# A change to a kernel

A Trainium2 kernel in raw Bass. Each change is traced through the code before it is run; then its result is given, and at the end why.

## The inputs

From the reference program:

~~~python
kernel_name = 'mk_gnn_ffn_d4_gnn_r16_9f5d5f'
~~~

The reference program's inputs, by name, type and shape:

~~~text
x: float32 [625, 768]
src: int32 [10000]
dst: int32 [10000]
edge_type_3: int32 [10000]
node_type_3: int32 [625]
L0_gnn_t: float32 []
L0_gnn_W1: float32 [768, 1536]
L0_gnn_b1: float32 [1536]
L0_gnn_bn_gamma: float32 [1536]
L0_gnn_bn_beta: float32 [1536]
L0_gnn_bn_mean: float32 [1536]
L0_gnn_bn_var: float32 [1536]
L0_gnn_W2: float32 [1536, 768]
L0_gnn_b2: float32 [768]
L0_ffn_gate_w: float32 [8, 768]
L0_ffn_w1: float32 [8, 768, 192]
L0_ffn_b1: float32 [8, 192]
L0_ffn_w2: float32 [8, 192, 768]
L0_ffn_b2: float32 [8, 768]
L1_gnn_W1: float32 [768, 768]
L1_gnn_b1: float32 [768]
L1_gnn_W2: float32 [768, 768]
L1_gnn_b2: float32 [768]
L1_ffn_router_w: float32 [8, 768]
L1_ffn_w1: float32 [8, 128, 768]
L1_ffn_w2: float32 [8, 768, 128]
L2_gnn_W1: float32 [1024, 768]
L2_gnn_att_src1: float32 [8, 128]
L2_gnn_att_dst1: float32 [8, 128]
L2_gnn_b1: float32 [1024]
L2_gnn_W2: float32 [768, 1024]
L2_gnn_att_src2: float32 [1, 768]
L2_gnn_att_dst2: float32 [1, 768]
L2_gnn_b2: float32 [768]
L2_ffn_slot_params: float32 [768, 8, 4]
L2_ffn_scale: float32 []
L2_ffn_W_down: float32 [8, 768, 96]
L2_ffn_b_down: float32 [8, 96]
L2_ffn_W_up: float32 [8, 96, 768]
L2_ffn_b_up: float32 [8, 768]
L3_gnn_node_emb: float32 [3, 128]
L3_gnn_w_rel1: float32 [3, 896, 896]
L3_gnn_w_root1: float32 [896, 896]
L3_gnn_b1: float32 [896]
L3_gnn_w_rel2: float32 [3, 896, 768]
L3_gnn_w_root2: float32 [896, 768]
L3_gnn_b2: float32 [768]
L3_gnn_w_rel3: float32 [3, 768, 768]
L3_gnn_w_root3: float32 [768, 768]
L3_gnn_b3: float32 [768]
L3_ffn_gate_w: float32 [8, 768]
L3_ffn_w1: float32 [8, 768, 192]
L3_ffn_b1: float32 [8, 192]
L3_ffn_w2: float32 [8, 192, 768]
L3_ffn_b2: float32 [8, 768]
~~~

## The kernel

This version passes the check below. Parts that the changes do not touch are left out, as marked.

~~~python
import numpy as np
import concourse.bass as bass
import concourse.mybir as mybir
from concourse.alu_op_type import AluOpType as ALU
from contextlib import ExitStack
f32, f32r = mybir.dt.float32, mybir.dt.float32r
bf16, i16, i32, u32 = mybir.dt.bfloat16, mybir.dt.int16, mybir.dt.int32, mybir.dt.uint32
ACT = mybir.ActivationFunctionType
AX = mybir.AxisListType
P = 128
NODES, D = 625, 768
NT, TN = 5, 125
NP = NODES + 1
CH = [(0, 314), (314, 312)]
KD = D // P
EDGES = 10000
ET = EDGES // TN
HALF = NP // 2
FRACTION = 2.0 ** -12
SPAN_TILES = (28, 28, 24)
SPANS = len(SPAN_TILES)
SPAN_FIRST = tuple(sum(SPAN_TILES[:i]) for i in range(SPANS))
OFFSET = 0.4375
# ... lines 24 to 29 stand in the diff
K1 = D1 // P
RELS = 3
# ... lines 32 to 41 left out
LN_EPS = 1e-5
# ... lines 43 to 45 left out
DOWN = {
# ... lines 47 to 51 left out
def down_units(key):
    k, _, chunks, per = DOWN[key]
# ... lines 54 to 60 left out
FIRST_UNIT, at = {}, 0
for kind, key in SEQ_A + SEQ_B + SEQ_C:
# ... lines 63 to 67 left out
COLS, at = {}, 0
# ... lines 69 to 78 left out
def plan_groups():
# ... lines 80 to 82 left out
    def add(label, idx, sem, value):
        where[label, idx] = len(groups)
        groups.append((sem, value))
        closing.append((label, idx))
    def turned_behind(label, sem, following, first=0, between=None):
# ... lines 88 to 91 left out
        for n in range(NT):
            add(label, NT + n, sem, first + NT + n + 1)
# ... lines 94 to 101 left out
    def several(label, n, sem, first=0, per=1):
        for i in range(n):
            add(label, i, sem, first + (i + 1) * per)
    def sweep(label, before_last=()):
        for i in range(SPANS * NT):
# ... lines 107 to 113 stand in the diff
        for j in range(jobs + lag):
            if j < jobs:
# ... lines 116 to 178 left out
    several("f2_combineT", 2, "f2_combineT_read")
    several("f2_tilde", 1, "f2_tilde_read")
    several("f2_hidden", 1, "f2_hidden_read")
# ... lines 182 to 194 stand in the diff
            several(f"{key}_agg{r}", 2 * k, f"{key}_low", 2 * k * r)
            if key == "g3c" and r == RELS - 1:
# ... lines 197 to 202 left out
def families():
    table = {}
    def family(kind, totals):
        base = 0
        for layer, total in totals:
            table[layer + "_" + kind] = (kind, base)
            base += total
    def each(layers, total):
        return [(s, total) for s in layers.split()]
# ... lines 212 to 214 left out
    for kind in ("aggregated", "centre"):
# ... lines 216 to 229 left out
    for kind, n in (("routed", 1), ("routerT_read", 2), ("shifted", 1), ("exp", 1), ("probs", 1), ("combine", 4),
                    ("cT_pad", 1), ("combineT", NT), ("cpad_clear", 1)):
        family(kind, each("f0 f1 f3", n))
    family("bias_full", [("g0", 16), ("f0", 64), ("g1", 16), ("g1b", 16), ("g2", 16), ("f2", 16), ("g3a", 16),
# ... lines 234 to 249 stand in the diff
        family(kind, [("g2p", HEADS * NT), ("g2q", NT)])
    family("asT_read", [("g2p", 8), ("g2q", 2)])
    for kind, n in (("uvT_read", 4), ("uv", 2), ("pads", 2)):
# ... lines 253 to 255 left out
def network(nc, x_in, edges_in, wa, wb, wc, cols_in, bias_in, rows_in, att_in, scalars_in, w_down_in,
            w_up_in, emb_in, types_in, out):
    ctx = ExitStack()
    with ctx:
        sems = {}
        def S(event):
            name = FAMILY.get(event, (event, 0))[0]
            if name not in sems:
                sems[name] = ctx.enter_context(nc.semaphore(name))
            return sems[name]
        def E(event, count):
            return S(event), count + FAMILY.get(event, (event, 0))[1]
# ... lines 268 to 271 left out
        def up32(n):
            return -(-n // 32) * 32
# ... lines 274 to 279 left out
        def at_(name, shape, dt, off):
            return nc.alloc_sbuf_tensor_at(name, shape, dt, offset=off)
# ... lines 282 to 284 left out
        XT = region(2 * up32(K1 * NP * 4) + 64)
        HT = region(2 * 12 * NP * 4)
        NM = region(2 * NT * D1 * 4)
        xt_lo_off = XT + up32(K1 * NP * 4)
# ... lines 289 to 291 left out
        nm_hi = at_("nm_hi", [TN, NT, D1], f32r, NM)
        nm_lo = at_("nm_lo", [TN, NT, D1], f32r, NM + NT * D1 * 4)
# ... lines 294 to 300 left out
        acc = at_("acc", [TN, NT, D1], f32, HT)
        rel = at_("rel", [TN, RELS, NT, NP], f32r, HT + 17920)
        OH = HT + 17920 + up32(RELS * NT * NP * 4)
        assert OH <= NM
        OSLOTS = 4
# ... lines 306 to 322 left out
        adj = new("adj", [TN, NT, NP], f32r)
# ... lines 324 to 327 left out
        bias = at_("bias", [P, D1], f32, bias_off)
        bias8 = at_("bias8", [P, D], f32, bias_off)
        TSLOTS = 6
        tmp_off = region(TSLOTS * CH[0][1] * 4)
        tmp = at_("tmp", [P, TSLOTS, CH[0][1]], f32, tmp_off)
        iota = new("iota", [TN, NP], i16)
# ... lines 334 to 351 left out
        edge = new("edge", [TN, 3, ET])
# ... lines 353 to 355 left out
        def sm(n):
            a = used_small[0]
            used_small[0] += n
            assert used_small[0] <= SMALL
            return small[:, a:a + n]
        stats, moments, rstd = sm(NT * 12), sm(NT * 2), sm(NT)
        t_col, slot_scale, tiny, rounder, unrounder = (sm(1) for _ in range(5))
# ... lines 363 to 366 left out
        logit8, prob8, hot8, top8, idx8f = (sm(NT * 8) for _ in range(5))
        sum8, run8 = sm(NT), sm(8)
        unfraction, t_eps, centre = sm(1), sm(1), sm(NT)
# ... lines 370 to 376 stand in the diff
        emb = at_("emb", [RELS, TYPE_DIM], f32, tmp_off + 3200)
        asT = at_("asT", [2, NP], f32, gat_small)
        uT = at_("uT", [HEADS, NP], f32, gat_small + up32(NP * 4))
# ... lines 380 to 404 left out
        slot_out = f2_new("slot_out", [SLOTS, D])
        col_peak, col_sum = f2_new("col_peak", [TN, NT]), f2_new("col_sum", [TN, NT])
# ... lines 407 to 422 stand in the diff
        banks = [ctx.enter_context(nc.psum_tensor(f"bank{b}", [P, 512], f32)) for b in range(8)]
# ... lines 424 to 429 stand in the diff
        def await_group(engine, label, i):
            engine.wait_ge(*E("group_closed", CLOSED[label, i] + 1))
        def f(ap):
            return ap.bitcast(f32)
# ... lines 434 to 446 left out
        def _(sp):
# ... lines 448 to 529 left out
        def _(act):
# ... lines 531 to 549 left out
            def normal_rows(s):
                for n in range(NT + TURN_LAG):
                    if n < NT:
                        act.wait_ge(*E(s + "_aggregated", n + 1))
                        act.activation(rstd[0:TN, n:n + 1], moments[0:TN, 2 * n + 1:2 * n + 2], ACT.Sqrt,
                                       bias=ln_eps[0:TN]).then_inc(S(s + "_std"), 1)
                        act.wait_ge(*E(s + "_centre", n + 1))
                        act.activation(rows_of[s][:, n], x[0:TN, n], ACT.Identity, bias=centre[0:TN, n:n + 1],
                                       scale=rstd[0:TN, n:n + 1]).then_inc(S(s + "_xn"), 1)
# ... lines 559 to 563 left out
            def nodes_high(full, width, src, high, before=0):
                for n in range(NT):
                    act.wait_ge(*E(full, before + n + 1))
                    act.activation(nm_hi[:, n, 0:width], src[:, n, 0:width], ACT.Copy).then_inc(S(high), 1)
# ... lines 568 to 573 left out
            def counts(label, target, span):
                for s in range(NT):
# ... lines 576 to 587 stand in the diff
                    act.wait_ge(*E(label + "_rounded", s + 1))
                    act.activation(target[:, s, 0:HALF], rounded[:, s], ACT.Identity, bias=unrounder[0:TN]
# ... lines 590 to 597 stand in the diff
                for j in range(jobs + TSLOTS - 1):
                    if j < jobs:
# ... lines 600 to 602 left out
                        if j >= TSLOTS:
                            act.wait_ge(*E(s + "_low", j - TSLOTS + 1))
# ... lines 605 to 789 left out
            act.dma_start(node_type_i[:], types_in.to_broadcast([RELS, NODES])).then_inc(S("types_loaded"), 16)
# ... lines 791 to 802 left out
            fill_bias("g3a_bias_full", 4, D1)
# ... lines 804 to 816 stand in the diff
                if key == "g3a":
# ... lines 818 to 827 left out
        def _(dve):
            done = [0]
            def link(ins):
                done[0] += 1
                ins.then_inc(S("dve_step"), 1)
                dve.wait_ge(*E("dve_step", done[0]))
            TT, TS, STT = dve.tensor_tensor, dve.tensor_scalar, dve.scalar_tensor_tensor
            def node_stats(n, c):
                return dve.bn_stats(stats[0:TN, 12 * n + 6 * c:12 * n + 6 * c + 6], x[0:TN, n, c * 384:(c + 1) * 384])
            def layer_norm(s, dst, measured=False, factor=None):
                if not measured:
                    for n in range(NT):
                        for c in range(2):
                            last = node_stats(n, c)
                    link(last)
                for n in range(NT):
                    last = dve.bn_aggr(moments[0:TN, 2 * n:2 * n + 2], stats[0:TN, 12 * n:12 * n + 12])
                link(last)
                TS(rstd[0:TN], moments[0:TN].rearrange("p (n k) -> p n k", k=2)[:, :, 1], LN_EPS, None, ALU.add
                   ).then_inc(S(s + "_var"), 1)
                dve.wait_ge(*E(s + "_std", 1))
                link(dve.reciprocal(rstd[0:TN], rstd[0:TN]))
                if factor is not None:
                    link(TT(rstd[0:TN], rstd[0:TN], factor[0:TN], ALU.mult))
                for n in range(NT):
                    TS(dst(n), x[0:TN, n], moments[0:TN, 2 * n:2 * n + 1], rstd[0:TN, n:n + 1], ALU.subtract, ALU.mult
                       ).then_inc(S(s + "_xn"), 1)
# ... lines 855 to 893 left out
            def clear_pad(name):
                dve.memset(f(xT_hi[:, :, NODES:NP]), 0.0).then_inc(S(name), 1)
                dve.memset(f(xT_lo[:, :, NODES:NP]), 0.0).then_inc(S(name), 1)
            def xT_low_half(label, k):
                clear_pad(label + "_pad")
                for i in range(2 * NT):
# ... lines 900 to 902 left out
                    TT(xT_lo[:, a:b, at], bank(label, i)[:, 0:(b - a) * TN].rearrange("p (k n) -> p k n", n=TN),
                       f(xT_hi[:, a:b, at]), ALU.subtract).then_inc(S(label + "_low"), 1)
            def nodes_low(width, src, high, low):
                for n in range(NT):
# ... lines 907 to 923 stand in the diff
                    TS(dst_hot[0:TN, k], iota[:, 0:HALF + 1], dst_place[:, t:t + 1], dst_adds[:, t:t + 1],
                       ALU.is_equal, ALU.mult).then_inc(S(label + "_hot"), 1)
                def settle(label, target, span):
                    for s in range(NT):
# ... lines 928 to 989 stand in the diff
                    ft, (c0, cn) = i // 2, CH[i % 2]
                    dve.wait_ge(*E(key + "_high", first + i + 1))
                    TT(xT_lo[:, ft, c0:c0 + cn], bank(label, i)[:, 0:cn], f(xT_hi[:, ft, c0:c0 + cn]), ALU.subtract
                       ).then_inc(S(key + "_low"), 1)
            def add_to_nodes(s, label, factor=None, between=None, tile=None):
# ... lines 995 to 1101 left out
            def clear_before(s, event, count):
                dve.wait_ge(*E(event, count))
                dve.memset(cpad[:], 0.0).then_inc(S(s + "_cpad_clear"), 1)
                dve.memset(f(cT[:, NODES:NP]), 0.0).then_inc(S(s + "_cT_pad"), 1)
                clear_pad(s + "_xT_pad")
            def expert_layer(s, tiles, tile=None):
# ... lines 1108 to 1114 left out
                    clear_pad("g2_xT_pad")
                add_to_nodes(s, s + "_down", tile=tile)
# ... lines 1117 to 1128 stand in the diff
            TS(sign, is_low, -2.0, 1.0, ALU.mult, ALU.add)
            def products(n):
                dve.wait_ge(*E("g0_exp", n + 1))
                STT(msg[:, n], msg[:, n], 1e-7, e_full[n % 2][:], ALU.add, ALU.mult).then_inc(S("g0_num_full"), 1)
                dve.wait_ge(*E("g0_exp_high", n + 1))
                TT(e_lo[:, n], e_full[n % 2][:], f(e_hi[:, n]), ALU.subtract).then_inc(S("g0_exp_low"), 1)
            def messages(span, q):
# ... lines 1136 to 1164 left out
                elif (span, q) == (2, 0):
# ... lines 1166 to 1168 left out
                    await_group(dve, "g0_maxB", 0)
                    STT(peak_all[0:TN, 1:2], bank("g0_maxB", 0)[0:TN, 0:1], -1.0, t_eps[0:TN], ALU.mult, ALU.add
# ... lines 1171 to 1177 stand in the diff
                TT(nm_lo[:, n, 0:D], msg[:, n], f(nm_hi[:, n, 0:D]), ALU.subtract).then_inc(S("g0_num_low"), 1)
            def columns():
                dve.wait_ge(*E("gates_high", 1))
                TT(gates[:, :, 1], cols[:, COLS["f0_gate"][0]:COLS["f3_gate"][1]].rearrange("p (k e) -> p k e", e=EXPERTS),
                   f(gates[:, :, 0]), ALU.subtract).then_inc(S("gates_split"), 1)
# ... lines 1183 to 1188 left out
            await_group(dve, "A", SPANS * NT - 1)
            dve.memset(f(xT_hi[:, :, NODES:NP]), 0.0).then_inc(S("g0_xT_pad"), 1)
# ... lines 1191 to 1193 left out
            for j in range(2 * KD + 1):
                if j < 2 * KD:
                    (c0, cn), ft = CH[j // KD], j % KD
                    at, T, R = slice(c0, c0 + cn), tmp[:, j % 2, 0:cn], tmp[:, 2 + j % 2, 0:cn]
# ... lines 1198 to 1453 left out
            TS(logitsT[:, 0:NODES], logitsT[:, 0:NODES], row_sum[:], None, ALU.mult).then_inc(S("f2_dispatchT"), 1)
            await_group(dve, "f2_dispatch", 0)
            dve.tensor_copy(dispatch[:].rearrange("p n s -> p (n s)"), bank("f2_dispatch", 0)[0:TN, 0:NT * SLOTS]
                            ).then_inc(S("f2_dispatch_read"), 1)
            for i, (a, b) in enumerate(((0, 4), (4, NT))):
# ... lines 1459 to 1482 stand in the diff
               ).then_inc(S("f2_hidden_read"), 1)
            for n in range(NT):
                await_group(dve, "g3_emb", n)
                dve.tensor_copy(acc[:, n, D:D1], bank("g3_emb", n)[0:TN, 0:TYPE_DIM]).then_inc(S("g3_emb_low"), 1)
            for c in range(2):
# ... lines 1488 to 1501 stand in the diff
                TS(inv, bank("g3_deg", r)[0:TN, 0:2 * NT].rearrange("p (n k) -> p n k", k=2)[:, :, 0], 1.0, None,
                   ALU.max).then_inc(S("g3_deg_read"), 1)
                dve.wait_ge(*E("g3_deg_read", r + 1))
# ... lines 1505 to 1511 stand in the diff
                    at = slice(n * TN, (n + 1) * TN)
                    dve.wait_ge(*E(key + "_hT_high", i + 1))
# ... lines 1514 to 1529 stand in the diff
                dve.wait_ge(*E(key + "_bias_full", 16))
                for i in range(2 * NT):
                    n, c = i % NT, i // NT
                    at = slice(c * width, (c + 1) * width)
# ... lines 1534 to 1539 stand in the diff
                    messages_low(key, f"{key}_agg{r}", k, 2 * k * r)
                    dve.wait_ge(*E(key + "_acc", 2 * NT * (r + 1)))
                    for i in range(2 * NT):
# ... lines 1543 to 1545 left out
                        STT(acc[:, n, at], bank(f"{key}_rel{r}", i)[0:TN, 0:width],
                            rel_inv[0:TN, r * NT + n:r * NT + n + 1], acc[:, n, at], ALU.mult, ALU.add
                            ).then_inc(S(key + "_acc"), 1)
                        if r == RELS - 1:
                            dve.wait_ge(*E(key + "_acc", 2 * NT * (r + 1) + i + 1))
                            if key != "g3c":
                                TS(acc[:, n, at], acc[:, n, at], 0.0, None, ALU.max
                                   ).then_inc(S({"g3a": "g3b", "g3b": "g3c"}[key] + "_nodes"), 1)
# ... lines 1554 to 1565 left out
        def _(pe):
            def open_bank(label, i):
                g = WHERE[label, i]
                if g >= 8:
                    pe.wait_ge(*E(*GROUPS[g - 8]))
                return banks[g % 8]
            closed = [0]
            def close(ins, label, i):
                assert CLOSED[label, i] == closed[0], (label, i)
                closed[0] += 1
                ins.then_inc(S("group_closed"), 1)
# ... lines 1577 to 1660 left out
            def of_rel(r):
                return lambda s, c0, cn: rel[:, r, s, c0:c0 + cn]
            def count_edges(label, before_last=None):
                def step(span, t, k, first=False, last_tile=False):
                    pe.wait_ge(*E(label + "_hot", t * 2 + (2 + 2 * SPAN_FIRST[span])))
                    rows = slice(0, TN + 1 if first else TN)
                    for s in range(NT):
                        if first:
                            open_bank(label, span * NT + s)
                        ins = pe.matmul(bank(label, span * NT + s)[0:TN, 0:HALF + 1],
                                        src_hot[rows, k, s * TN:(s + 1) * TN], dst_hot[rows, k],
                                        start=first, stop=last_tile)
                        if last_tile:
                            close(ins, label, span * NT + s)
                    if not last_tile:
                        ins.then_inc(S(label + "_hot_used"), 1)
                for span, tiles in enumerate(SPAN_TILES):
                    if span == SPANS - 1 and before_last:
                        before_last()
                    for t in range(OSLOTS):
                        step(span, t, t, first=t == 0)
                    with pe.Fori(1, tiles // OSLOTS - 1) as q:
                        for k in range(OSLOTS):
                            step(span, q * OSLOTS + k, k)
                    for k in range(OSLOTS):
                        step(span, tiles - OSLOTS + k, k, last_tile=k == OSLOTS - 1)
            def degrees(label, i, counts_of):
                dst = open_bank(label, i)
                for n in range(NT):
                    for s in range(NT):
                        last = pe.matmul(dst[0:TN, 2 * n:2 * n + 2], counts_of(s, n * TN, TN), ones_r[0:TN, 0:2],
                                         start=s == 0, stop=s == NT - 1)
                close(last, label, i)
# ... lines 1694 to 1970 left out
            for c in range(2):
                for n in range(NT):
# ... lines 1973 to 1993 stand in the diff
                        degrees("g3_deg", r, of_rel(r))
                    gather(f"{key}_agg{r}", k, of_rel(r), key + "_nodes", lambda j, s: s + 1 if j == 0 else 0)
                    first = 2 * k * r
                    down(key, f"{key}_rel{r}", xT_hi, xT_lo,
                         lambda t: pe.wait_ge(*E(key + "_low", first + 2 * t + 2)), feed=r + 1,
# ... lines 1999 to 2011 left out
def laid_out(i):
# ... lines 2013 to 2015 left out
    def tiles(v):
# ... lines 2017 to 2023 left out
    for key, n in feeds.items():
# ... lines 2025 to 2071 left out
~~~

## The check

Each version is built for the chip and then run in the instruction-level simulator with its race detector on. The run must end, and the outputs must be finite and agree with the reference within bounds. A version can fail by a data race, a semaphore race, a deadlock, NaN or inf, wrong values, a read of memory that it has not written, or a refusal by the build. The simulator fills memory that was never written with NaN and refuses most reads of bytes that still belong to an earlier tile.

## Change 1, to the kernel above

~~~diff
--- before.py
+++ after.py
@@ -24,6 +24,20 @@
 assert sum(SPAN_TILES) == ET and SPANS == 3 and SPAN_TILES[-1] // 4 > 5
 assert max(SPAN_TILES) * TN < 4096 and max(SPAN_TILES) * TN * FRACTION - OFFSET < 0.5
 ROUNDER = 1.5 * 2.0 ** 23
+R_SLOTS = 8
+R_WIDE = 456
+R_NARROW = NP - R_WIDE
+R_BANKS = ((0, 1, True), (0, 3, False), (1, 2, True), (2, 3, True), (3, 4, True), (3, 5, False), (4, 5, True))
+R_STAGGER = (0, 1, 3, 4, 6, 7, 9)
+R_ENDS = (20, 49)
+R_RANKS = len(R_BANKS)
+R_DRAINS = SPANS * R_RANKS
+def r_first(p, r):
+    return R_ENDS[p - 1] + R_STAGGER[r] + 1 if p else 0
+def r_last(p, r):
+    return R_ENDS[p] + R_STAGGER[r] if p < SPANS - 1 else ET - 1
+assert 3 * R_NARROW <= 512 and all((r_last(p, r) - r_first(p, r) + 1) * TN * FRACTION - OFFSET < 0.5
+                                   for p in range(SPANS) for r in range(R_RANKS))
 LASTS = (SPANS - 1) * 5
 TYPE_DIM = 128
 D1 = D + TYPE_DIM
@@ -107,7 +121,7 @@
             if i == LASTS:
                 for group in before_last:
                     add(*group)
-            add(label, i, label + "_counted", i + 1)
+            add(label, i, label + "_settled", i + 1)
     def ffn(f, tiles):
         several(f + "_routerT", 2, f + "_routerT_read")
         jobs, lag = 2 * tiles, EXPERT_LAG
@@ -182,13 +196,12 @@
     several("g3_emb", NT, "g3_emb_low")
     several("f2_up", 2, "f2_up_read")
     several("f2_down", 2 * NT, "f2_x")
-    for r in range(RELS - 1):
-        sweep(f"R{r}")
+    several("R", R_DRAINS, "R_taken")
     for key, k in (("g3a", K1), ("g3b", K1), ("g3c", KD)):
         several(key + "_hT", 2 * NT, key + "_hT_low")
+        several(key + "_root", 2 * NT, key + "_acc", 0)
         if key == "g3a":
             several("g3_deg", RELS - 1, "g3_deg_read")
-        several(key + "_root", 2 * NT, key + "_acc", 0)
         for r in range(RELS):
             if key == "g3a" and r == RELS - 1:
                 add("g3_deg", r, "g3_deg_read", r + 1)
@@ -234,16 +247,12 @@
                          ("g3b", 16), ("g3c", 16), ("f3", 64)])
     family("rows_clear", each("f0 f3", 1))
     family("rows_split", each("f0 f3", 3))
-    family("hot", each("A R0 R1", 2 * ET))
-    family("hot_used", each("A R0 R1", ET - SPANS))
-    for kind in ("rounded", "counted"):
-        family(kind, each("A R0 R1", SPANS * NT))
-    family("whole", each("A R0 R1", NT))
-    family("whole_added", each("A R0 R1", LASTS))
-    family("fraction_added", each("A R0 R1", LASTS))
-    family("counts_ready", each("A R0 R1", NT))
     family("nodes", each("g3b g3c", 2 * NT))
     family("acc", each("g3a g3b g3c", 2 * NT * FEEDS))
+    for kind, a, r in (("hot", 2 * ET, 2 * ET), ("hot_used", ET - SPANS, ET - SPANS), ("rounded", SPANS * NT, R_DRAINS),
+                       ("whole", NT, R_RANKS), ("settled", SPANS * NT, R_DRAINS), ("counts_ready", NT, R_RANKS),
+                       ("fraction", LASTS, R_RANKS)):
+        family(kind, [("A", a), ("R", r)])
     for kind, n in (("asB_read", 2), ("max_done", NT), ("uvB_read", 4), ("shift", NT), ("leaky", NT), ):
         family(kind, [("g2p", n * HEADS), ("g2q", n)])
     for kind in ("powers", "prob"):
@@ -370,7 +379,7 @@
         is_low, sign, ln_eps = sm(1), sm(1), sm(1)
         sel8 = sm(SLOTS)
         a_src, a_dst, a_src5, a_max = (sm(NT * 8) for _ in range(4))
-        no_edge, slot_sum = sm(NT), sm(KD * 4)
+        no_edge, slot_sum, unoffset = sm(NT), sm(KD * 4), sm(1)
         a_part = sm(NT * 4)
         rstd_1 = a_part[:, 0:NT]
         idx8 = new("idx8", [P, NT * 8], u32)
@@ -407,16 +416,21 @@
         row_peak, row_sum = f2_new("row_peak", [SLOTS, 1]), f2_new("row_sum", [SLOTS, 1])
         f2_junk = f2_new("f2_junk", [TN, D])
         node_type_i = at_("node_type_i", [RELS, NODES], i32, tmp_off)
-        types = at_("types", [TN, ET], f32, xt_lo_off + 6400)
-        src_plus = at_("src_plus", [TN, ET], f32, xt_lo_off + 6400 + 320)
-        rel_source = at_("rel_source", [TN, RELS - 1, ET], f32, xt_lo_off + 6400 + 640)
+        r_src = at_("r_src", [P, R_SLOTS, NODES], bf16, XT)
+        r_dst = at_("r_dst", [P, R_SLOTS, NP], bf16, XT + up32(R_SLOTS * NODES * 2))
+        r_fraction = at_("r_fraction", [TN, 2 + NT * NP], f32, HT + 17920 + NT * NP * 4 - 8)[:, 2:].rearrange(
+            "p (n k) -> p n k", n=NT)
+        r_value = at_("r_value", [TN, 2, ET], f32, xt_lo_off + up32(KD * NP * 4) + 1024)
+        r_zeros = at_("r_zeros", [P, 3 * R_NARROW], bf16, XT + up32(R_SLOTS * NODES * 2) + up32(R_SLOTS * NP * 2))
+        r_taken = at_("r_taken", [TN, R_RANKS, 512], f32, HT + 42976)
+        r_rounded = at_("r_rounded", [TN, 3, 512], f32, tmp_off)
+        assert 42976 + R_RANKS * 2048 <= 2 * 12 * NP * 4 and 3 * 2048 <= TSLOTS * CH[0][1] * 4
         rounded = at_("rounded", [TN, NT, HALF], f32, tmp_off)
         assert NT * HALF * 4 <= TSLOTS * CH[0][1] * 4
         parts_off = XT + up32(OSLOTS * (NODES + 2 * HALF) * 2) + 704
         fraction_parts = at_("fraction_parts", [TN, NT, HALF], f32, up32(parts_off))
         assert up32(parts_off) + NT * HALF * 4 <= xt_lo_off
-        fraction_sums = {"A": at_("fraction_sums_A", [TN, NT, HALF], f32, HT + 52224),
-                         "R": at_("fraction_sums_R", [TN, NT, HALF], f32, xt_lo_off)}
+        fraction_sums = at_("fraction_sums", [TN, NT, HALF], f32, HT + 52224)
         dst_place = at_("dst_place", [TN, ET], f32, XT + up32(OSLOTS * (NODES + 2 * HALF) * 2) + 64)
         dst_adds = at_("dst_adds", [TN, ET], f32, XT + up32(OSLOTS * (NODES + 2 * HALF) * 2) + 64 + 320)
         type_hot = at_("type_hot", [RELS, NODES], f32, tmp_off + 3712)
@@ -424,6 +438,14 @@
         block = ctx.enter_context(nc.Block())
         def bank(label, i):
             return banks[WHERE[label, i] % 8]
+        def r_view(buffer, d):
+            s0, s1, wide = R_BANKS[d % R_RANKS]
+            if wide:
+                return buffer[0:TN, 0:R_WIDE]
+            return buffer[0:TN, 0:(s1 - s0) * R_NARROW].rearrange("p (s n) -> p s n", n=R_NARROW)
+        def r_target(counts, d):
+            s0, s1, wide = R_BANKS[d % R_RANKS]
+            return counts[:, s0, 0:R_WIDE] if wide else counts[:, s0:s1, R_WIDE:NP]
         def col(name, i=None):
             a, b = COLS[name]
             return cols[:, a:b] if i is None else cols[:, a + i:a + i + 1]
@@ -576,12 +598,10 @@
                     i = span * NT + s
                     await_group(act, label, i)
                     if span == 1:
-                        act.wait_ge(*E(label + "_counted", s + 1))
+                        act.wait_ge(*E(label + "_settled", s + 1))
                         act.wait_ge(*E(label + "_whole", s + 1))
                     elif span > 1:
                         act.wait_ge(*E(label + "_whole_added", i - 2 * NT + 1))
-                    elif label == "R1":
-                        act.wait_ge(*E("R0_whole_added", LASTS - NT + s + 1))
                     act.activation(rounded[:, s], bank(label, i)[0:TN, 0:HALF], ACT.Identity,
                                    bias=rounder[0:TN]).then_inc(S(label + "_rounded"), 1)
                 for s in range(NT if span == 0 else 0):
@@ -590,8 +610,8 @@
                                    ).then_inc(S(label + "_whole"), 1)
             def second_half(label, target):
                 for s in range(NT):
-                    act.wait_ge(*E(label + "_fraction_added", LASTS - NT + s + 1))
-                    act.activation(target[:, s, HALF:NP], fraction_sums[label[0]][:, s], ACT.Identity,
+                    act.wait_ge(*E(label + "_fraction", LASTS - NT + s + 1))
+                    act.activation(target[:, s, HALF:NP], fraction_sums[:, s], ACT.Identity,
                                    bias=unfraction[0:TN], scale=-1 / FRACTION).then_inc(S(label + "_counts_ready"), 1)
             def hidden(s, tiles, func, scale_bias, full):
                 jobs = 2 * tiles
@@ -804,13 +824,41 @@
             root_of_variance("g3")
             act.wait_ge(*E("g3_emb_low", NT))
             nodes_high("g3_xn", D1, acc, "g3a_nodes_high")
-            for r in range(RELS - 1):
-                for span in range(SPANS):
-                    counts(f"R{r}", rel[:, r], span)
-                second_half(f"R{r}", rel[:, r])
+            def take(d):
+                await_group(act, "R", d)
+                if d >= R_RANKS:
+                    act.wait_ge(*E("R_settled", d - R_RANKS + 1))
+                act.activation(r_view(r_taken[:, d % R_RANKS], d), r_view(bank("R", d), d), ACT.Identity,
+                               bias=unoffset[0:TN]).then_inc(S("R_taken"), 1)
+            def round_taken(d):
+                act.wait_ge(*E("R_taken", d + 1))
+                if d >= 3:
+                    act.wait_ge(*E("R_settled", d - 2))
+                act.activation(r_view(r_rounded[:, d % 3], d), r_view(r_taken[:, d % R_RANKS], d), ACT.Identity,
+                               bias=rounder[0:TN]).then_inc(S("R_rounded"), 1)
+            for d in range(R_DRAINS - R_RANKS):
+                take(d)
+                round_taken(d)
+                if d < R_RANKS:
+                    act.wait_ge(*E("R_rounded", d + 1))
+                    act.activation(r_target(rel[:, 0], d), r_view(r_rounded[:, d % 3], d), ACT.Identity, bias=unrounder[0:TN]
+                                   ).then_inc(S("R_whole"), 1)
+            for d in range(R_DRAINS - R_RANKS, R_DRAINS):
+                take(d)
+            def last_counts():
+                for d in range(R_DRAINS - R_RANKS, R_DRAINS + 2):
+                    if d < R_DRAINS:
+                        round_taken(d)
+                    if d >= R_DRAINS - R_RANKS + 2:
+                        i = d - 2
+                        act.wait_ge(*E("R_fraction", i - 2 * R_RANKS + 1))
+                        act.activation(r_target(rel[:, 1], i), r_target(r_fraction, i), ACT.Identity, bias=unfraction[0:TN],
+                                       scale=-1 / FRACTION).then_inc(S("R_counts_ready"), 1)
             for key, k, full in (("g3a", K1, "g3_xn"), ("g3b", K1, "g3b_nodes"), ("g3c", KD, "g3c_nodes")):
                 xT_high(key + "_hT", k)
-                if key != "g3a":
+                if key == "g3a":
+                    last_counts()
+                else:
                     nodes_high(full, k * P, acc, key + "_nodes_high", NT)
                 for r in range(RELS):
                     messages_high(key, f"{key}_agg{r}", k)
@@ -907,17 +955,17 @@
                     dve.wait_ge(*E(high, n + 1))
                     TT(nm_lo[:, n, 0:width], src[:, n, 0:width], f(nm_hi[:, n, 0:width]), ALU.subtract
                        ).then_inc(S(low), 1)
-            def split_destinations(before):
+            def split_destinations():
                 link(TS(dst_adds[:], edge[:, 1], float(HALF), None, ALU.is_ge))
                 TS(dst_place[:], dst_adds[:], -float(HALF), None, ALU.mult).then_inc(S("dst_split"), 1)
-                dve.wait_ge(*E("dst_split", before + 1))
+                dve.wait_ge(*E("dst_split", 1))
                 TT(dst_place[:], dst_place[:], edge[:, 1], ALU.add).then_inc(S("dst_split"), 1)
                 TS(dst_adds[:], dst_adds[:], FRACTION - 1.0, 1.0, ALU.mult, ALU.add).then_inc(S("dst_split"), 1)
-                dve.wait_ge(*E("dst_split", before + 3))
+                dve.wait_ge(*E("dst_split", 3))
             def offset_row():
                 dve.memset(src_hot[96:P, 0], 1.0).then_inc(S("offset_row"), 1)
                 dve.memset(dst_hot[96:P, 0], -OFFSET).then_inc(S("offset_row"), 1)
-            def one_hots(sweeps, offsets, behind=None, during=None):
+            def one_hots(label, source, target, during):
                 def hot(label, source, t, k):
                     TS(src_hot[0:TN, k], iota[:, 0:NODES], source[:, t:t + 1], None, ALU.is_equal
                        ).then_inc(S(label + "_hot"), 1)
@@ -928,62 +976,45 @@
                         i = span * NT + s
                         dve.wait_ge(*E(label + "_rounded", i + 1))
                         if span > 1:
-                            dve.wait_ge(*E(label + "_fraction_added", i - 2 * NT + 1))
-                        elif span and label == "R1":
-                            dve.wait_ge(*E("R0_fraction_added", LASTS - NT + s + 1))
-                        elif label == "R1":
-                            dve.wait_ge(*E("R0_counts_ready", s + 1))
-                        dst = fraction_parts[:, s] if span else fraction_sums[label[0]][:, s]
+                            dve.wait_ge(*E(label + "_fraction", i - 2 * NT + 1))
+                        dst = fraction_parts[:, s] if span else fraction_sums[:, s]
                         STT(dst, rounded[:, s], -ROUNDER, bank(label, i)[0:TN, 0:HALF],
-                            ALU.add, ALU.subtract).then_inc(S(label + "_counted"), 1)
+                            ALU.add, ALU.subtract).then_inc(S(label + "_settled"), 1)
                 def add_parts(label, target, span, s):
                     i = span * NT + s
-                    dve.wait_ge(*E(label + "_counted", i + 1))
-                    total = fraction_sums[label[0]][:, s]
+                    dve.wait_ge(*E(label + "_settled", i + 1))
+                    total = fraction_sums[:, s]
                     if span > 1:
-                        dve.wait_ge(*E(label + "_fraction_added", i - 2 * NT + 1))
-                    TT(total, total, fraction_parts[:, s], ALU.add).then_inc(S(label + "_fraction_added"), 1)
+                        dve.wait_ge(*E(label + "_fraction", i - 2 * NT + 1))
+                    TT(total, total, fraction_parts[:, s], ALU.add).then_inc(S(label + "_fraction"), 1)
                     dve.wait_ge(*E(label + "_whole", s + 1))
                     if span > 1:
                         dve.wait_ge(*E(label + "_whole_added", i - 2 * NT + 1))
                     STT(target[:, s, 0:HALF], rounded[:, s], -ROUNDER, f(target[:, s, 0:HALF]), ALU.add, ALU.add
                         ).then_inc(S(label + "_whole_added"), 1)
-                dve.wait_ge(*E("offset_row", offsets))
-                spans = [(label, source, target, span) for label, source, target in sweeps for span in range(SPANS)]
-                for n, (label, source, target, span) in enumerate(spans):
-                    first, tiles = SPAN_FIRST[span], SPAN_TILES[span]
+                dve.wait_ge(*E("offset_row", 3))
+                for span, (first, tiles) in enumerate(zip(SPAN_FIRST, SPAN_TILES)):
                     for t in range(OSLOTS):
-                        if n:
-                            before, last = spans[n - 1][0], spans[n - 1][3]
+                        if span:
                             if t < OSLOTS - 1:
-                                dve.wait_ge(*E(before + "_hot_used", SPAN_FIRST[last] + SPAN_TILES[last] - last
-                                               - OSLOTS + t + 1))
+                                dve.wait_ge(*E(label + "_hot_used", first - span + 1 - OSLOTS + t + 1))
                             else:
-                                await_group(dve, before, last * NT + NT - 1)
+                                await_group(dve, label, span * NT - 1)
                         hot(label, source, first + t, t)
-                    if n:
-                        before, _, its_target, last = spans[n - 1]
-                        if during:
-                            during(span, 0)
-                        settle(before, its_target, last)
-                        if last == SPANS - 1:
-                            for s in range(NT):
-                                add_parts(before, its_target, last, s)
-                        if behind:
-                            behind(n)
+                    if span:
+                        during(span, 0)
+                        settle(label, target, span - 1)
                     for q in range(1, tiles // OSLOTS):
                         for k in range(OSLOTS):
                             dve.wait_ge(*E(label + "_hot_used", first - span + (q - 1) * OSLOTS + k + 1))
                             hot(label, source, first + q * OSLOTS + k, k)
                         if 1 < span and q <= NT:
                             add_parts(label, target, span - 1, q - 1)
-                        if during:
-                            during(span, q)
-                label, _, target, span = spans[-1]
-                settle(label, target, span)
+                        during(span, q)
+                settle(label, target, SPANS - 1)
                 for s in range(NT):
-                    add_parts(label, target, span, s)
-                dve.wait_ge(*E(label + "_fraction_added", LASTS))
+                    add_parts(label, target, SPANS - 1, s)
+                dve.wait_ge(*E(label + "_fraction", LASTS))
                 dve.wait_ge(*E(label + "_whole_added", LASTS))
             def messages_low(key, label, k, first=0):
                 for i in range(2 * k):
@@ -1117,12 +1148,13 @@
             dve.memset(ln_eps, LN_EPS)
             dve.memset(rounder, ROUNDER)
             dve.memset(unrounder, -ROUNDER)
+            dve.memset(unoffset, -OFFSET)
             dve.memset(unfraction, SPANS * OFFSET / FRACTION).then_inc(S("offset_row"), 1)
             offset_row()
             dve.memset(tiny, 1e-30)
             dve.wait_ge(*E("edges_loaded", 16))
             link(dve.tensor_copy(edge[:], e_int[0:TN]))
-            split_destinations(0)
+            split_destinations()
             dve.wait_ge(*E("consts", CONSTS))
             dve.tensor_copy(iota8, idx8[:, 0:8])
             dve.tensor_copy(rel_index, idx8[:, 8:9])
@@ -1171,7 +1203,7 @@
                         ).then_inc(S("g0_maxB_read"), 1)
                 elif span == 2 and q > 1:
                     products(q - 2)
-            one_hots([("A", edge[:, 0], adj)], 3, during=messages)
+            one_hots("A", edge[:, 0], adj, messages)
             products(NT - 1)
             for n in range(NT):
                 dve.wait_ge(*E("g0_num_high", n + 1))
@@ -1459,24 +1491,29 @@
                 await_group(dve, "f2_combineT", i)
                 dve.tensor_copy(combineT[:, a * TN:b * TN], bank("f2_combineT", i)[0:SLOTS, 0:(b - a) * TN]
                                 ).then_inc(S("f2_combineT_read"), 1)
+            TS(r_value[:, 0], edge[:, 2], 0.0, None, ALU.is_equal)
+            link(TS(r_value[:, 1], edge[:, 2], 1.0, FRACTION, ALU.is_equal, ALU.mult))
+            link(TT(r_value[:, 0], r_value[:, 0], r_value[:, 1], ALU.add))
+            def relation_hot(t):
+                k = t % R_SLOTS
+                if t >= R_SLOTS:
+                    used, ended = t - R_SLOTS, [r_last(p, R_RANKS - 1) for p in range(SPANS)]
+                    if used in ended:
+                        await_group(dve, "R", R_RANKS * ended.index(used) + R_RANKS - 1)
+                    else:
+                        dve.wait_ge(*E("R_hot_used", used + 1 - sum(e < used for e in ended)))
+                TS(r_src[0:TN, k], iota[:, 0:NODES], edge[:, 0, t:t + 1], None, ALU.is_equal).then_inc(S("R_hot"), 1)
+                TS(r_dst[0:TN, k], iota[:, 0:NP], edge[:, 1, t:t + 1], r_value[:, 0, t:t + 1], ALU.is_equal, ALU.mult
+                   ).then_inc(S("R_hot"), 1)
+            dve.memset(r_zeros[:], 0.0).then_inc(S("R_zeros"), 1)
+            for t in range(R_SLOTS):
+                relation_hot(t)
             await_group(dve, "f2_tilde", 0)
             dve.tensor_copy(tildeT[:].rearrange("p k s -> p (k s)"), bank("f2_tilde", 0)[:, 0:KD * SLOTS]
                             ).then_inc(S("f2_tilde_read"), 1)
             dve.memset(hidden_diag[:], 0.0).then_inc(S("f2_diag_clear"), 1)
             dve.wait_ge(*E("types_loaded", 16))
             TS(type_hot[:], node_type_i[:], rel_index[0:RELS], None, ALU.is_equal).then_inc(S("type_hot"), 1)
-            link(dve.tensor_copy(types[:], edge[:, 2]))
-            TS(src_plus[:], edge[:, 0], 1.0, None, ALU.add)
-            for r in range(RELS - 1):
-                last = TS(rel_source[:, r], types[:], float(r), None, ALU.is_equal)
-            link(last)
-            for r in range(RELS - 1):
-                last = TT(rel_source[:, r], rel_source[:, r], src_plus[:], ALU.mult)
-            link(last)
-            for r in range(RELS - 1):
-                last = TS(rel_source[:, r], rel_source[:, r], -1.0, None, ALU.add)
-            link(last)
-            split_destinations(3)
             await_group(dve, "f2_hidden", 0)
             TT(slot_hidden[:], bank("f2_hidden", 0)[0:SLOT_H, 0:SLOTS].rearrange("p (e s) -> p e s", s=4),
                col("b_down")[0:SLOT_H].unsqueeze(2).to_broadcast([SLOT_H, 8, 4]), ALU.add
@@ -1488,14 +1525,53 @@
                 await_group(dve, "f2_up", c)
                 dve.tensor_copy(slot_out[:, c * 384:(c + 1) * 384], bank("f2_up", c)[0:SLOTS, 0:384]
                                 ).then_inc(S("f2_up_read"), 1)
-            add_to_nodes("f2", "f2_down")
-            def low_nodes(n):
-                if n <= NT:
-                    dve.wait_ge(*E("g3a_nodes_high", n))
-                    TT(nm_lo[:, n - 1], acc[:, n - 1], f(nm_hi[:, n - 1]), ALU.subtract).then_inc(S("g3a_nodes_low"), 1)
-            offset_row()
-            layer_norm("g3", lambda n: acc[:, n, 0:D], True)
-            one_hots([(f"R{r}", rel_source[:, r], rel[:, r]) for r in range(RELS - 1)], 5, low_nodes)
+            for i in range(2 * NT):
+                n, at = i % NT, slice(i // NT * 384, (i // NT + 1) * 384)
+                await_group(dve, "f2_down", i)
+                TT(x[0:TN, n, at], bank("f2_down", i)[0:TN, 0:384], x[0:TN, n, at], ALU.add).then_inc(S("f2_x"), 1)
+            def settle_relations(d):
+                taken, rounded_ = r_view(r_taken[:, d % R_RANKS], d), r_view(r_rounded[:, d % 3], d)
+                whole, fraction = r_target(rel[:, 0], d), r_target(r_fraction, d)
+                dve.wait_ge(*E("R_rounded", d + 1))
+                if d < R_RANKS:
+                    STT(fraction, rounded_, -ROUNDER, taken, ALU.add, ALU.subtract).then_inc(S("R_settled"), 1)
+                    return
+                STT(taken, rounded_, -ROUNDER, taken, ALU.add, ALU.subtract).then_inc(S("R_parts"), 1)
+                dve.wait_ge(*E("R_parts", d - R_RANKS + 1))
+                dve.wait_ge(*E("R_settled", d - R_RANKS + 1))
+                ins = TT(fraction, fraction, taken, ALU.add)
+                if d >= 2 * R_RANKS:
+                    ins.then_inc(S("R_fraction"), 1)
+                else:
+                    dve.wait_ge(*E("R_whole", d - R_RANKS + 1))
+                STT(whole, rounded_, -ROUNDER, f(whole), ALU.add, ALU.add).then_inc(S("R_settled"), 1)
+            dve.wait_ge(*E("f2_x", 2 * NT))
+            for t in range(R_SLOTS, ET):
+                relation_hot(t)
+                i = t - R_SLOTS
+                if i < 2 * NT:
+                    last = node_stats(i // 2, i % 2)
+                elif i == 2 * NT:
+                    link(last)
+                    for n in range(NT):
+                        last = dve.bn_aggr(moments[0:TN, 2 * n:2 * n + 2], stats[0:TN, 12 * n:12 * n + 12])
+                elif i == 2 * NT + 1:
+                    link(last)
+                    TS(rstd[0:TN], moments[0:TN].rearrange("p (n k) -> p n k", k=2)[:, :, 1], LN_EPS, None, ALU.add
+                       ).then_inc(S("g3_var"), 1)
+                elif i == 2 * NT + 2:
+                    dve.wait_ge(*E("g3_std", 1))
+                    link(dve.reciprocal(rstd[0:TN], rstd[0:TN]))
+                for n in range(NT):
+                    if i == 2 * NT + 3 + n:
+                        TS(acc[:, n, 0:D], x[0:TN, n], moments[0:TN, 2 * n:2 * n + 1], rstd[0:TN, n:n + 1],
+                           ALU.subtract, ALU.mult).then_inc(S("g3_xn"), 1)
+                    if i == 2 * NT + 6 + n:
+                        dve.wait_ge(*E("g3a_nodes_high", n + 1))
+                        TT(nm_lo[:, n], acc[:, n], f(nm_hi[:, n]), ALU.subtract).then_inc(S("g3a_nodes_low"), 1)
+                for d in range(R_DRAINS - R_RANKS):
+                    if t == r_last(d // R_RANKS, d % R_RANKS) + R_SLOTS + 1:
+                        settle_relations(d)
             def degrees(r):
                 inv = rel_inv[0:TN, r * NT:(r + 1) * NT]
                 await_group(dve, "g3_deg", r)
@@ -1505,7 +1581,7 @@
                 link(dve.reciprocal(inv, inv))
             for key, k, width in (("g3a", K1, 448), ("g3b", K1, 384), ("g3c", KD, 384)):
                 if key == "g3a":
-                    dve.wait_ge(*E("R1_counts_ready", NT))
+                    await_group(dve, "R", R_DRAINS - 1)
                 clear_pad(key + "_hT_pad")
                 for i in range(2 * NT):
                     n, (a, b) = i // 2, ((0, 4), (4, k))[i % 2]
@@ -1514,16 +1590,8 @@
                     TT(xT_lo[:, a:b, at], bank(key + "_hT", i)[:, 0:(b - a) * TN].rearrange("p (k n) -> p k n", n=TN),
                        f(xT_hi[:, a:b, at]), ALU.subtract).then_inc(S(key + "_hT_low"), 1)
                 if key == "g3a":
-                    for r in range(RELS - 1):
-                        degrees(r)
-                    for s in range(NT):
-                        dve.wait_ge(*E("R0_whole_added", LASTS))
-                        dve.wait_ge(*E("R0_counts_ready", NT))
-                        TT(rel[:, 2, s], f(adj[:, s]), f(rel[:, 0, s]), ALU.subtract).then_inc(S("others"), 1)
-                    for s in range(NT):
-                        dve.wait_ge(*E("R1_counts_ready", s + 1))
-                        dve.wait_ge(*E("others", s + 1))
-                        TT(rel[:, 2, s], f(rel[:, 2, s]), f(rel[:, 1, s]), ALU.subtract).then_inc(S("last_relation"), 1)
+                    for d in range(R_DRAINS - R_RANKS, R_DRAINS):
+                        settle_relations(d)
                 else:
                     nodes_low(k * P, acc, key + "_nodes_high", key + "_nodes_low")
                 dve.wait_ge(*E(key + "_nodes_low", NT))
@@ -1534,6 +1602,18 @@
                     await_group(dve, key + "_root", i)
                     TT(acc[:, n, at], bank(key + "_root", i)[0:TN, 0:width], bias[0:TN, at], ALU.add
                        ).then_inc(S(key + "_acc"), 1)
+                    if key == "g3a" and i == NT - 1:
+                        dve.wait_ge(*E("R_settled", R_DRAINS))
+                        dve.wait_ge(*E("R_counts_ready", R_RANKS))
+                        for s in range(NT):
+                            TT(rel[:, 2, s], f(adj[:, s]), f(rel[:, 0, s]), ALU.subtract).then_inc(S("others"), 1)
+                        for s in range(NT):
+                            dve.wait_ge(*E("others", s + 1))
+                            TT(rel[:, 2, s], f(rel[:, 2, s]), f(rel[:, 1, s]), ALU.subtract
+                               ).then_inc(S("last_relation"), 1)
+                if key == "g3a":
+                    for r in range(RELS - 1):
+                        degrees(r)
                 for r in range(RELS):
                     if key == "g3a" and r == RELS - 1:
                         degrees(r)
@@ -1973,21 +2053,38 @@
                     dst = open_bank("f2_down", c * NT + n)
                     close(pe.matmul(dst[0:TN, 0:384], combineT[:, n * TN:(n + 1) * TN],
                                     slot_out[:, c * 384:(c + 1) * 384], start=True, stop=True), "f2_down", c * NT + n)
-            pe.wait_ge(*E("offset_row", 5))
-            for r in range(RELS - 1):
-                count_edges(f"R{r}")
+            pe.wait_ge(*E("R_zeros", 1))
+            for t in range(ET):
+                k = t % R_SLOTS
+                pe.wait_ge(*E("R_hot", 2 * t + 2))
+                for r, (s0, s1, wide) in enumerate(R_BANKS):
+                    p = next(p for p in range(SPANS) if t <= r_last(p, r))
+                    d, at, cn = R_RANKS * p + r, *((slice(0, R_WIDE), R_WIDE) if wide else (slice(R_WIDE, NP), R_NARROW))
+                    if t == r_first(p, r):
+                        open_bank("R", d)
+                        if not wide:
+                            pe.matmul(bank("R", d)[0:TN, 0:(s1 - s0) * cn], r_src[0:TN, k, 0:TN],
+                                      r_zeros[0:TN, 0:(s1 - s0) * cn], start=True, stop=False)
+                    for c, s in enumerate(range(s0, s1)):
+                        last = pe.matmul(bank("R", d)[0:TN, c * cn:(c + 1) * cn], r_src[0:TN, k, s * TN:(s + 1) * TN],
+                                         r_dst[0:TN, k, at], start=t == r_first(p, r) and wide,
+                                         stop=t == r_last(p, r) and s == s1 - 1)
+                    if t == r_last(p, r):
+                        close(last, "R", d)
+                    elif r == R_RANKS - 1:
+                        last.then_inc(S("R_hot_used"), 1)
             for key, k, ready in (("g3a", K1, "g3_xn"), ("g3b", K1, "g3b_nodes"), ("g3c", KD, "g3c_nodes")):
                 if key == "g3a":
                     pe.wait_ge(*E("g3_emb_low", NT))
                 transposes(key + "_hT", acc, k, ready, 0 if key == "g3a" else NT)
-                if key == "g3a":
-                    for r in range(RELS - 1):
-                        pe.wait_ge(*E(f"R{r}_whole_added", LASTS))
-                        pe.wait_ge(*E(f"R{r}_counts_ready", NT))
-                        degrees("g3_deg", r, of_rel(r))
                 pe.wait_ge(*E(key + "_hT_pad", 2))
                 down(key, key + "_root", xT_hi, xT_lo, lambda k: None,
                      tile_ready=lambda n: pe.wait_ge(*E(key + "_hT_low", 2 * n + 2)))
+                if key == "g3a":
+                    pe.wait_ge(*E("R_settled", R_DRAINS))
+                    pe.wait_ge(*E("R_counts_ready", R_RANKS))
+                    for r in range(RELS - 1):
+                        degrees("g3_deg", r, of_rel(r))
                 for r in range(RELS):
                     if key == "g3a" and r == RELS - 1:
                         pe.wait_ge(*E("last_relation", NT))
~~~

### Trace

1. The hunks in order.
   - Constants: 7 ranks × 3 spans = 21 drains.
   - Plan: `several("R", 21, "R_taken")`, and the root groups now precede `g3_deg`.
   - Families: "hot", "rounded", "settled", "whole", "counts_ready" and "fraction" are shared by A and R.
   - Small column `unoffset`.
   - New buffers `r_src`, `r_dst`, `r_zeros` and `r_value` in XT, `r_fraction` and `r_taken` in HT, `r_rounded` in tmp.
   - Views `r_view` and `r_target`.
   - ACT: takes, roundings and `last_counts`.
   - DVE: `one_hots` for A only, `relation_hot`, `settle_relations`, the layer norm spread over tiles, and the degrees moved.
   - PE: one sweep over 80 tiles, degrees after root.

2. Does the A sweep still compute the same? The wait was `SPAN_FIRST[last]+SPAN_TILES[last]-last-OSLOTS+t+1`. With last = span-1 that is first-span+1-4+t+1, the new text exactly. The group wait `span*NT-1` equals last*NT+4. `offset_row` receives 1+2 = 3 and the wait is for 3. The A path is unchanged apart from its names.

3. Arithmetic. The weight is 1 for type 0 and 2^-12 for type 1, both exact in bf16. The longest span is tiles 0..29 (rank 6) or 50..79 (rank 0): 30·125/4096 − 0.4375 = 0.478, below 0.5. `take` adds −OFFSET, rounding yields the whole part, and the remainder is OFFSET − c·F. The sum over three spans, times −1/F, plus 3·OFFSET/F, gives c. A zero column gives round(−0.4375) = 0 and count 0. Blocks (0), (1), (2), (3), (4) wide cover columns 0..455. Narrow (0..2) and (3..4) cover 456..625, and 3·170 = 510 ≤ 512. Every cell is covered once.

4. Do groups close in planned order? Span 0 closes at t = 20, 21, 23, 24, 26, 27, 29. Span 1 closes at 49..58, and span 2 all at 79 in rank order. That is d = 0..20, matching `CLOSED`. Then hT, root and deg follow on PE in the plan's new order.

5. The narrow PSUM groups. Is an accumulation bit cleared by a neighbour? A zero matmul with `start=True` covers all cn·(s1−s0) columns, and later writes use start False. The Trainium skill's PSUM page says `first_mm` clears the whole bank's bits and later matmuls add where the bit is set. One start per bank is therefore right. Wide groups have a single column range. `stop` lands only on the last block; per the same page it has no effect on the chip.

6. Slot reuse. `R_hot_used` rises once per t except at 29, 58 and 79. For t = 37, used = 29 is in `ended`, so group 6 is awaited. For t = 38, used = 30 waits 30+1−1 = 30, the value after tile 30. For t = 79, used = 71 waits 72−2 = 70. These agree with the increments, and the family total ET−3 = 77 fits.

7. Can PE, ACT and DVE lock?
   - d = 0..6 need `f2_x` 3..9, and DVE adds those before `relation_hot(8)`.
   - PE at t = 22 opens d = 8 and needs `R_taken` 1. ACT reaches `take(0)` only after `nodes_high` 5, hence `g3_xn` 5, issued at DVE t = 25. Its hot needs tile 17, and PE has done 21. No loop.
   - DVE t = 28 waits `g3a_nodes_high` 5, available after t = 25.
   - PE t = 28 (d = 12) needs `take(4)`, behind `round_taken(3)`, which needs `R_settled` 1. That is DVE t = 29, needing tile 21. Open.
   - d = 13 at t = 30 needs `take(5)`, hence `R_settled` 2, DVE t = 30, tile 22. Open.
   - d = 19 at t = 57 needs `take(11)`, behind `round_taken(10)`, `R_settled` 8, DVE t = 58, tile 50. Open.
   - d = 20 at t = 59 needs `take(12)`, `R_settled` 9, DVE t = 59, tile 51. Open.

8. The tail. `take(20)` needs `R_settled` 14, from DVE t = 58+9 = 67. The first hT group needs `take(13)`, which is reached. ACT then runs `xT_high` and `last_counts`. DVE runs the hT low halves and then settles 14..20. `round_taken(17)` waits `R_settled` 15, which DVE supplies with no wait on drain 17. DVE at root i = 4 waits `R_counts_ready` 7, and ACT needs only `R_fraction` 1..7, already produced. Nothing cycles.

9. Data hazards in `settle_relations`. `taken` is rewritten in place, then `R_parts` d−6 is awaited before the add. The previous fraction and whole of d−7 are covered by `R_settled` d−6. ACT's initial whole is covered by `R_whole` d−6. The TT without an increment sits before the STT that raises `R_settled` in DVE's FIFO. Reuse of `taken` waits `R_settled` d−6, which follows both readers.

10. Is `r_rounded` overwritten while ACT's own `R_whole` copy reads it? `round_taken(d)` waits only `R_settled` d−2 for DVE. But it also waits `R_taken` d+1, whose `take(d)` was issued after the copy of d−3 on ACT's strict FIFO. That own-engine wait closes it.

11. Bytes in XT. `r_src` 0..10000, `r_dst` 10016..20032, `r_zeros` 20032..21052, `r_value` 17536+15040+1024 = 33600..34240, in a region of 35136. No mutual overlap. The xT writes come after group R 20 on DVE, and on ACT after the hT groups, which PE closes later. What f2 keeps in XT while the first eight hots are written stands in left-out lines. The printed router results are already awaited there, but `f2_new` placement is unseen.

12. Bytes in HT. `rel` starts at 17920; rel[:,1] spans 30440..42960 and `r_fraction` starts at 30432+8 = 30440, so the final ACT pass works in place element by element. `r_taken` spans 42976..57312 and overlaps only rel[:,2] inside `rel`. "others" is preceded by `R_settled` 21 and `R_counts_ready` 7, and the ACT reads of `r_taken` precede both. `r_rounded` reuses tmp after PE has consumed `type_hot` and `emb`, since a closed R group is later on PE.

13. The spread layer norm. `link(last)` at i = 10 attaches an increment to the bn_stats issued before `relation_hot(18)`. No other link lies between, so `dve_step` numbering holds. bn_aggr, variance, `g3_std`, reciprocal and xn are each separated by a wait. x is guarded by `f2_x` 10. At i = 13+n acc is written, and at 16+n its low half waits `g3a_nodes_high`.

14. Operands. The hots are single-source tensor_scalar with fp32 scalar columns. ACT reads PSUM and writes SBUF. STT inputs are both SBUF at partition 0. GpSimd is not involved. The extra small column is under an assert whose `SMALL` is unseen, and a few more semaphore names appear against an unseen total.

15. Weighing. No printed line yields a cycle, a race or a wrong count. What is left is unseen: f2's use of XT, the small-column and semaphore budgets, and how the simulator treats the single `stop` of a narrow bank. The riskiest new access is the write of rel[:,2] over `r_taken`, closed by `dve.wait_ge(*E("R_settled", R_DRAINS))` together with the `R_counts_ready` wait. The forecast is that the version passes.

Verdict before the run: it passes the check (chance of passing: 77 in 100).

### Result

The version passed the check. It also gave the right result on a Trainium2 chip.

## Why change 1 passed

A near version deadlocked:

~~~text
DeadlockException: Deadlock detected!
simulate(): machine quiescent with 43 timeline(s) still parked — deadlock:
  core 0 I-12792: parked on SemWait { wait: SyncWait { sync_type: semaphore, id: 196, ant_name: Some("acc"), wait_mode: sem_ge_imm, wait_value: Some(1), wait_reg: None }, receive_overhead_ns: 29 }
  core 0 I-12811: par
~~~

From that version to this one:

~~~diff
--- before.py
+++ after.py
@@ -852,5 +852,5 @@
                     if d >= R_DRAINS - R_RANKS + 2:
                         i = d - 2
-                        act.wait_ge(*E("R_fraction", i - R_RANKS + 1))
+                        act.wait_ge(*E("R_fraction", i - 2 * R_RANKS + 1))
                         act.activation(r_target(rel[:, 1], i), r_target(r_fraction, i), ACT.Identity, bias=unfraction[0:TN],
                                        scale=-1 / FRACTION).then_inc(S("R_counts_ready"), 1)
~~~

The easiest place to break was the handshake at the tail. `settle_relations` raises `R_fraction` only `if d >= 2 * R_RANKS`, so drains 14 to 20 give seven increments, matching `("fraction", LASTS, R_RANKS)`. `last_counts` waits `i - 2 * R_RANKS + 1`, which is 1 to 7 for i = 14 to 20. Each is met: `round_taken(i)` stands two trips earlier on ACT, and DVE settles drain i after it.

The near version waited `i - R_RANKS + 1`, 8 to 14. Value 8 never comes. ACT parks at i = 14, after `round_taken(16)`. `round_taken(17)` never runs, so DVE stops at `R_rounded` 18 inside the settling of drain 17, ahead of the g3a root reads. No `g3a_acc` increment follows. The message shows a timeline parked on `acc` with wait_value 1. It does not name the engine; likely it is PE opening the bank eight groups after the first g3a root group. Since `acc` is a family starting at g3a, 1 is its first increment.

The rule comes from the code: a wait may not exceed the total that its semaphore's increments add up to; here, at 1 each and counted from R's base in the family, that is the number of increments the producer's condition allows.

The trace in hindsight. The forecast was right. Step 8 decided it: ACT needs `R_fraction` 1 to 7, and seven increments exist. Step 15 named the write of rel[:,2] over `r_taken` as the riskiest access; that is closed as stated, but the near run failed at the `R_fraction` wait instead. The doubts of steps 11, 14 and 15 rested on left-out lines: f2's use of XT, the small-column budget and the semaphore total. The pass settles these for the checker, and the chip run gave the right result. Step 15's doubt about the single `stop` of a narrow bank is settled for the simulator by the pass; for the chip the PSUM page says `last_mm` has no observable effect.

To carry over. When an increment sits under a condition on the loop index, count how often the condition holds and compare that with the first and last value of each wait. Then follow what the waiting engine still owes the producer.
